# A change to a kernel

A Trainium2 kernel in Tile for eight cores. Each change is traced through the code before it is run; then its result is given, and at the end why.

## The inputs

From the reference program:

~~~python
kernel_name = 'mk_adj_preln_d2_adj_64_eb52b3'
_drawn_inputs = setup_float32
def setup_float32(seed: int = 0):
    np.random.seed(seed)
    _w = jnp.asarray
    def _rec_inputs():
        import jax
        import jax.numpy as jnp
        _gk = jax.random.key(0)
        x = -0.006082 + 1.001 * jax.random.normal(jax.random.fold_in(_gk, 1), (128, 128, 64), jnp.float32)
        _a = jax.random.bernoulli(jax.random.fold_in(_gk, 2), 0.0625, (128, 128, 128))
        _a = jnp.logical_or(_a, jnp.swapaxes(_a, -1, -2))
        _a = jnp.logical_or(_a, jnp.eye(128, dtype=bool))
        _af = _a.astype(jnp.float32)
        _af = _af * jax.random.uniform(jax.random.fold_in(_gk, 3), (128, 128, 128), jnp.float32, 0.05, 4.42607)
        adj = _af
        return x, adj
    x, adj = _rec_inputs()
    def _L0_gnn_setup():
        import jax, jax.numpy as jnp
        import numpy as np
        key = jax.random.key(0)
        ks = jax.random.split(key, 6)
        B, N, F, H, O = (2, 512, 64, 192, 64)
        x = jax.random.normal(ks[0], (B, N, F), dtype=jnp.float32)
        adj = jax.random.normal(ks[1], (B, N, N), dtype=jnp.float32)
        W1 = jax.random.normal(ks[2], (2 * F, H), dtype=jnp.float32) * (1.0 / np.sqrt(2 * F))
        b1 = jax.random.normal(ks[3], (H,), dtype=jnp.float32) * 0.02
        W2 = jax.random.normal(ks[4], (H, O), dtype=jnp.float32) * (1.0 / np.sqrt(H))
        b2 = jax.random.normal(ks[5], (O,), dtype=jnp.float32) * 0.02
        return {'x': x, 'adj': adj, 'W1': W1, 'b1': b1, 'W2': W2, 'b2': b2}
    _L0_gnn_all = _L0_gnn_setup()
    _L0_gnn_in = {k: v for k, v in _L0_gnn_all.items() if k in ('W1', 'b1', 'W2', 'b2', )}
    del _L0_gnn_all
    def _L1_gnn_setup():
        import jax, jax.numpy as jnp
        import numpy as np
        B, N, F_IN, F_OUT = (32, 2048, 64, 64)
        key = jax.random.key(0)
        k1, k2, k3 = jax.random.split(key, 3)
        vertices = jax.random.normal(k1, (B, N, F_IN), dtype=jnp.float32)
        g_mat = jax.random.uniform(k2, (B, N, N), dtype=jnp.float32)
        W = jax.random.normal(k3, (F_OUT, F_IN), dtype=jnp.float32) * (1.0 / np.sqrt(F_IN))
        return {'vertices': vertices, 'g_mat': g_mat, 'W': W}
    _L1_gnn_all = _L1_gnn_setup()
    _L1_gnn_in = {k: v for k, v in _L1_gnn_all.items() if k in ('W', )}
    del _L1_gnn_all
    return {
        "x": x,
        "adj": adj,
        "L0_gnn_W1": _L0_gnn_in["W1"],
        "L0_gnn_b1": _L0_gnn_in["b1"],
        "L0_gnn_W2": _L0_gnn_in["W2"],
        "L0_gnn_b2": _L0_gnn_in["b2"],
        "L1_gnn_W": _L1_gnn_in["W"],
    }
def setup_float32(seed=0):
    import zlib
    import numpy as np
    out = dict(_drawn_inputs(seed))
    spreads = {}
    factors = {}
    for name, (base, spread) in spreads.items():
        noise = np.random.default_rng([zlib.crc32(name.encode()), seed]).standard_normal(out[name].shape)
        drawn = base * np.exp(spread * noise) if base else spread * noise
        out[name] = jnp.asarray(drawn.astype(out[name].dtype))
    for name, factor in factors.items():
        out[name] = (out[name] * factor).astype(out[name].dtype)
    return out
def setup_inputs():
    return {k: jnp.asarray(v).astype(jnp.bfloat16) for k, v in setup_float32(0).items()}
~~~

## The kernel

This version passes the check below.

~~~python
from contextlib import ExitStack
import concourse.bass as bass
from concourse import mybir
from concourse.masks import make_identity, make_upper_triangular
BF = mybir.dt.bfloat16
F32 = mybir.dt.float32
ALU = mybir.AluOpType
ACTF = mybir.ActivationFunctionType
ENG = mybir.EngineType
NG = 16
NP = 8
F = 64
H = 192
T0 = 19
EB = 128
NON = 512.0
GROUPS = [[0], [1, 2], [3, 4], [5, 6], [7]]
SLOTG = [[0], [1, 2], [3, 4], [5, 6, 7]]
POOLT = ()
STEP = 1600.0
LAG = 3
FBP = 5
XH = T0 // 2
CHUNKS = ["A0", "B0", "A1", "B1", "XA", "XB", "L"]
LAST = ["A0", "A1", "XA", "L", "B0", "B1", "XB"]
def input_shard_spec():
    s = ("core_a", "core_b", "hbm")
    return {"x": (s, None, None), "adj": (s, None, None)}
def kernel(tc, ins, outs):
    nc = tc.nc
    x, adj, out = ins["x"], ins["adj"], outs[0]
    w1, b1, w2, b2, wl1 = (ins[k] for k in ("L0_gnn_W1", "L0_gnn_b1", "L0_gnn_W2", "L0_gnn_b2", "L1_gnn_W"))
    mm = nc.tensor.matmul
    kw = dict(skip_group_check=True)
    act = nc.scalar.activation
    dve, pool = nc.vector, nc.gpsimd
    with ExitStack() as es:
        cst = es.enter_context(tc.sbuf_pool(name="cst", bufs=1))
        wk = es.enter_context(tc.sbuf_pool(name="wk", bufs=2))
        wk3 = es.enter_context(tc.sbuf_pool(name="wk3", bufs=3))
        ev = es.enter_context(tc.sbuf_pool(name="ev", bufs=4))
        pg = es.enter_context(tc.psum_pool(name="pg", bufs=2))
        pa = es.enter_context(tc.psum_pool(name="pa", bufs=1))
        pm = es.enter_context(tc.psum_pool(name="pm", bufs=3))
        A = cst.tile([128, NG, 128], BF, name="A")
        X = cst.tile([128, NG, F], BF, name="X")
        W1 = cst.tile([128, 2, H], BF, name="W1")
        W2t = cst.tile([128, F], BF, name="W2t")
        W2bd = cst.tile([128, 128], BF, name="W2bd")
        Wn = cst.tile([128, 128], BF, name="Wn")
        b22 = cst.tile([128, 256], BF, name="b22")
        b1b = cst.tile([128, 448], BF, name="b1b")
        h2s = [cst.tile([128, 192], BF, name=f"h2_{k}") for k in range(3)]
        b1T = cst.tile([128, 256], BF, name="b1T")
        W2x = cst.tile([128, F], BF, name="W2x")
        RC = cst.tile([128, 448], BF, name="RC")
        RN = cst.tile([128, 448], BF, name="RN")
        LP = cst.tile([128, 512], BF, name="LP")
        b1r = cst.tile([128, H], BF, name="b1r")
        VC = cst.tile([128, 128], BF, name="VC")
        ident = cst.tile([128, 128], BF, name="ident")
        tri = cst.tile([128, 128], BF, name="tri")
        stri = cst.tile([128, 128], BF, name="stri")
        trb = cst.tile([128, 128], BF, name="trb")
        iot = cst.tile([128, EB], F32, name="iot")
        iob = cst.tile([128, EB], F32, name="iob")
        o128 = cst.tile([128, 128], BF, name="o128")
        epsc = cst.tile([128, 1], F32, name="epsc")
        zero = cst.tile([128, 1], F32, name="zero")
        wz = cst.tile([128, 128], BF, name="wz")
        warm = cst.tile([128, 1], F32, name="warm")
        mhalf = cst.tile([128, NG], F32, name="mhalf")
        m128 = cst.tile([128, 128], BF, name="m128")
        one = cst.tile([128, 1], BF, name="one")
        S1 = cst.tile([128, H], BF, name="S1")
        W1bT = cst.tile([128, 256], BF, name="W1bT")
        WTbd = cst.tile([128, 128], BF, name="WTbd")
        XR = cst.tile([128, NG, F], F32, name="XR")
        adjT = cst.tile([128, NG * 128], BF, name="adjT")
        RK = cst.tile([128, NG * 128], BF, name="RK")
        mk = cst.tile([128, NG * 128], BF, name="mk")
        mvx = cst.tile([128, NG, 2], F32, name="mvx")
        rsx = cst.tile([128, NG], F32, name="rsx")
        mks = cst.tile([128, NG * 128], BF, name="mks")
        nem = cst.tile([128, NG * 128], BF, name="nem")
        ones = cst.tile([128, 128], BF, name="ones")
        t0c = cst.tile([128, 1], F32, name="t0c")
        offs = cst.tile([128, 2, NG], F32, name="offs")
        offb = cst.tile([128, NG], BF, name="offb")
        E8 = [cst.tile([128, 8, 2, F], BF, name=f"E8_{p}") for p in range(NP - 1)]
        E8 += [cst.tile([128, 8, F], BF, name=f"E8_{NP - 1}{g}") for g in range(2)]
        def adj_load(eng, a, b):
            eng.dma_start(out=A[:, a:b, :], in_=adj[a:b].rearrange("g j k -> j g k"))
        def x_load(eng, a, b):
            eng.dma_start(out=X[:, a:b, :], in_=x[a:b].rearrange("g j f -> j g f"))
        def gcols(g, n=1):
            return slice(g * 128, (g + n) * 128)
        clock = {"now": 0.0, "pool": 4000.0}
        def on_pool(ns):
            clock["pool"] = max(clock["pool"], clock["now"]) + ns
            return clock["pool"] + 400.0
        def layernorm_stats(xin, n, tag, quick=None):
            st = wk3.tile([128, n, 6], F32, name=f"st{tag}")
            mv = wk3.tile([128, n, 2], F32, name=f"mv{tag}")
            for g in range(n):
                dve.bn_stats(out=st[:, g, :], in_=xin[:, g, :])
            for g in range(n):
                dve.bn_aggr(out=mv[:, g, :], in_=st[:, g, :])
            rs = wk3.tile([128, n], F32, name=f"rs{tag}")
            if quick is not None:
                act(rs[:], mv[:, :, 1], ACTF.Sqrt, bias=epsc[:])
                dve.tensor_tensor(quick[:], xin, mv[:, :, 0:1].broadcast_to([128, 2, F]), op=ALU.subtract)
                dve.reciprocal(rs[:], rs[:])
            else:
                pool.tensor_scalar(rs[:], mv[:, :, 1], 1e-5, None, op0=ALU.add)
                pool.tensor_tensor(rs[:], rs[:], mhalf[:, 0:n], op=ALU.pow)
            return mv, rs
        def ranks(grp):
            g0, n = 2 * grp[0], 2 * len(grp)
            c = gcols(g0, n)
            yield "P"
            pt = pm.tile([128, n * 128], BF, name="pt", tag="mp")
            for g in range(n):
                nc.tensor.transpose(pt[:, gcols(g)], A[:, g0 + g, :], ident[:])
            yield "E"
            if g0:
                act(adjT[:, c], pt[:], ACTF.Copy)
                yield "E"
            dve.tensor_scalar(mk[:, c], adjT[:, c] if g0 else pt[:], 0.0, None, op0=ALU.is_gt)
            yield "P"
            pr = pm.tile([128, n * 128], F32, name="pr", tag="mp")
            mm(pr[:], lhsT=trb[:], rhs=mk[:, c], start=True, stop=True)
            yield "E"
            act(RK[:, c], pr[:], ACTF.Copy, bias=NON)
            if not g0:
                yield "E"
                act(adjT[:, c], pt[:], ACTF.Copy)
            yield "E"
            dve.tensor_scalar(mks[:, c], RK[:, c], float(T0), None, op0=ALU.is_lt)
        def degrees(g0, n):
            yield "P"
            pd = pm.tile([128, n], F32, name="pd", tag="mp")
            for g in range(n):
                mm(pd[:, g : g + 1], lhsT=mk[:, gcols(g0 + g)], rhs=one[:], start=(g == 0), stop=True, **kw)
            yield "E"
            ov = wk.tile([128, n], BF, name="ov")
            dve.tensor_scalar(ov[:], pd[:], float(-T0), 0.0, op0=ALU.add, op1=ALU.max)
            yield "P"
            pf = pm.tile([128, 2, n], F32, name="pf", tag="mp")
            mm(pf[:, 0, :], lhsT=stri[:], rhs=ov[:], start=True, stop=True, **kw)
            mm(pf[:, 1, :], lhsT=tri[:], rhs=ov[:], start=False, stop=True, **kw)
            yield "E"
            act(offs[:, :, g0 : g0 + n], pf[:], ACTF.Copy)
            pool.tensor_copy(offb[:, g0 : g0 + n], offs[:, 0, g0 : g0 + n])
        def overflow_edges(grp, lohi, lob, res, pfx="", RK=RK):
            g0, n = 2 * grp[0], 2 * len(grp)
            pl = cst if pfx else wk
            yield "P"
            pk = pm.tile([128, n * 128], BF, name="pk", tag="mp")
            for g in range(n):
                nc.tensor.transpose(pk[:, gcols(g)], RK[:, gcols(g0 + g)], ident[:])
            yield "E"
            rkN = pl.tile([128, n, 128], BF, name=pfx + "rkN")
            act(rkN[:].rearrange("p g k -> p (g k)"), pk[:], ACTF.Copy)
            jl = pl.tile([128, n, EB], BF, name=pfx + "jl")
            jh = pl.tile([128, n, EB], BF, name=pfx + "jh")
            J = pl.tile([128, n, EB], BF, name=pfx + "J")
            for g in range(n):
                for k, t in ((0, jl), (1, jh)):
                    pool.tensor_scalar(t[:, g, :], iot[:], lohi[:, k, g0 + g : g0 + g + 1], None, op0=ALU.is_ge)
                pool.tensor_tensor(J[:, g, :], jl[:, g, :], jh[:, g, :], op=ALU.subtract)
                wake = on_pool(1480)
                yield "E"
            yield wake + 1200.0
            yield "P"
            pj = pm.tile([128, n * 128], BF, name="pj", tag="mp")
            for g in range(n):
                nc.tensor.transpose(pj[:, gcols(g)], J[:, g, :], ident[:])
            yield "E"
            JT = pl.tile([128, n, 128], BF, name=pfx + "JT")
            act(JT[:].rearrange("p g j -> p (g j)"), pj[:], ACTF.Copy)
            yield "P"
            pq = pm.tile([128, n, EB], F32, name="pq", tag="mp")
            for g in range(n):
                mm(pq[:, g, :], lhsT=rkN[:, g, :], rhs=J[:, g, :], start=(g == 0), stop=False, **kw)
                mm(pq[:, g, :], lhsT=lob[:, g0 + g : g0 + g + 1].broadcast_to([128, 128]), rhs=J[:, g, :], start=False, stop=True, **kw)
            yield "E"
            K = pl.tile([128, n, EB], BF, name=pfx + "K")
            dve.tensor_tensor(K[:], pq[:], iob[:].unsqueeze(1).broadcast_to([128, n, EB]), op=ALU.is_equal)
            for i, p in enumerate(grp):
                res[p] = (J, JT, K, 2 * i)
        def moments(g0, n, quick=False):
            yield "E"
            st = wk.tile([128, n, 6], F32, name="sta")
            for g in range(0, n, 2):
                if g:
                    yield "E"
                m = min(g + 2, n)
                for u in range(g, m):
                    dve.bn_stats(out=st[:, u, :], in_=X[:, g0 + u, :])
                for u in range(g, m):
                    dve.bn_aggr(out=mvx[:, g0 + u, :], in_=st[:, u, :])
            c = slice(g0, g0 + n)
            if quick:
                act(rsx[:, c], mvx[:, c, 1], ACTF.Sqrt, bias=epsc[:])
                yield "E"
                dve.reciprocal(rsx[:, c], rsx[:, c])
                return
            pool.tensor_scalar(rsx[:, c], mvx[:, c, 1], 1e-5, None, op0=ALU.add)
            pool.tensor_tensor(rsx[:, c], rsx[:, c], mhalf[:, 0:n], op=ALU.pow)
            on_pool(900)
        def nodes(p, res, pfx="", X=X, mvx=mvx, rsx=rsx):
            pl = cst if pfx else wk3
            yield "E"
            u = slice(2 * p, 2 * p + 2)
            hn = pl.tile([128, 2, F], BF, name=pfx + "hn")
            if p > 1:
                xm = pl.tile([128, 2, F], F32, name="xma")
                pool.tensor_tensor(xm[:], X[:, u, :], mvx[:, u, 0:1].broadcast_to([128, 2, F]), op=ALU.subtract)
                pool.tensor_tensor(hn[:], xm[:], rsx[:, u].unsqueeze(2).broadcast_to([128, 2, F]), op=ALU.mult)
                yield on_pool(800)
            else:
                for g in range(2):
                    dve.tensor_scalar(hn[:, g, :], X[:, 2 * p + g, :], mvx[:, 2 * p + g, 0:1], rsx[:, 2 * p + g : 2 * p + g + 1], op0=ALU.subtract, op1=ALU.mult)
            yield "P"
            ph = pm.tile([128, 128], BF, name="ph", tag="mp")
            nc.tensor.transpose(ph[:], hn[:].rearrange("p g f -> p (g f)"), ident[:])
            def bias():
                pc = pm.tile([128, 448], F32, name="pc", tag="mp")
                mm(pc[:], lhsT=m128[:], rhs=b1b[:], start=True, stop=False)
                return pc
            late = p >= 3
            pc = bias() if p == 0 and not pfx else None
            yield "E"
            hT = pl.tile([128, 128], BF, name=pfx + "hT")
            dve.tensor_scalar(hT[:], ph[:], 0.0, None, op0=ALU.max)
            yield "P"
            if late:
                pc = pm.tile([128, 448], F32, name="pc", tag="mp")
                mm(pc[:], lhsT=hT[:], rhs=RC[:], start=True, stop=True)
            else:
                pc = pc or bias()
                mm(pc[:], lhsT=hT[:], rhs=RC[:], start=False, stop=True)
            yield "E"
            C = pl.tile([128, 448], BF, name=pfx + "C")
            if late:
                dve.tensor_tensor(C[:], pc[:], b1b[:], op=ALU.subtract)
            else:
                act(C[:], pc[:], ACTF.Copy)
            d = res.setdefault(p, {})
            d["C"], d["hT"] = C, hT
            if not pfx:
                yield "P"
                pat = pm.tile([128, 512], F32, name="pat", tag="mp")
                for b in range(4):
                    mm(pat[:, gcols(b)], lhsT=LP[:, gcols(b)], rhs=hT[:], start=True, stop=True, **kw)
                yield "E"
                aT = pl.tile([128, 512], BF, name="aT")
                act(aT[:], pat[:], ACTF.Copy)
                d["aT"] = aT
            yield "P"
            pan = pm.tile([128, 448], F32, name="pan", tag="mp")
            mm(pan[:], lhsT=hT[:], rhs=RN[:], start=True, stop=True)
            yield "E"
            AN = pl.tile([128, 448], BF, name=pfx + "AN")
            act(AN[:], pan[:], ACTF.Copy)
            if not pfx:
                ra = pl.tile([128, 512], BF, name="ra")
                dve.tensor_scalar(ra[:], aT[:], -1.0, 0.0, op0=ALU.mult, op1=ALU.min)
                d["ra"] = ra
            d["AN"] = AN
        def overflow_add(p, ovf, nd, acc, pfx=""):
            J, JT, K, o = ovf[p]
            C, AN = nd[p]["C"], nd[p]["AN"]
            pl = cst if pfx else wk
            yield "P"
            pe = pm.tile([128, 384], F32, name="pe", tag="mp")
            for g in range(2):
                mm(pe[:, gcols(g)], lhsT=C[:, gcols(g)], rhs=K[:, o + g, :], start=(g == 0), stop=False, **kw)
                mm(pe[:, gcols(g)], lhsT=AN[:, gcols(g)], rhs=J[:, o + g, :], start=False, stop=True, **kw)
            for M, oh in ((C, K), (AN, J)):
                for g in range(2):
                    mm(pe[:, 256:384], lhsT=M[:, 256 + 64 * g : 384 + 64 * g], rhs=oh[:, o + g, :], start=False, stop=(M is AN and g == 1), **kw)
            yield "E"
            RO = pl.tile([128, 384], BF, name=pfx + "RO")
            act(RO[:], pe[:], ACTF.Relu, scale=-1.0)
            yield "P"
            py = pm.tile([128, 256], F32, name="py", tag="mp")
            mm(py[:, 0:64], lhsT=RO[:, 0:128], rhs=W2t[:], start=True, stop=False, **kw)
            mm(py[:, 64:128], lhsT=RO[:, 128:256], rhs=W2t[:], start=False, stop=False, **kw)
            mm(py[:, 0:128], lhsT=RO[:, 256:384], rhs=W2bd[:], start=False, stop=True, **kw)
            late = p >= 3
            mm(py[:, 128:256], lhsT=nd[p]["hT"][:], rhs=VC[:], start=False, stop=late, **kw)
            if not late:
                mm(py[:], lhsT=o128[:], rhs=b22[:], start=False, stop=True, **kw)
            yield "E"
            YD = pl.tile([128, 256], BF, name=pfx + "YD")
            if late:
                dve.tensor_tensor(YD[:], py[:], b22[:], op=ALU.add)
            else:
                act(YD[:], py[:], ACTF.Copy)
            Y = YD[:, 0:128]
            if pfx:
                yield "P"
                fa = pm.tile([128, 128], F32, name="fa", tag="mp")
                for g in range(2):
                    mm(fa[:, g * F : (g + 1) * F], lhsT=JT[:, o + g, :], rhs=Y[:, g * F : (g + 1) * F], start=(g == 0), stop=True, **kw)
                yield "E"
                dve.tensor_tensor(acc[p], fa[:].rearrange("p (g f) -> p g f", g=2), acc[p], op=ALU.add)
            else:
                nd[p]["YD"] = YD
        def overflow_sum(p, ovf, nd, acc):
            JT, o = ovf[p][1], ovf[p][3]
            YD, rz = nd[p]["YD"], nd[p]["rz"]
            yield nd[p]["rzt"]
            yield "P"
            late = p in based
            a = pm.tile([128, 128], F32, name="late", tag="mp") if late else None
            for g in range(2):
                o1, o2 = slice(g * F, (g + 1) * F), slice(128 + g * F, 128 + (g + 1) * F)
                t, first = (a[:, o1], g == 0) if late else target(p, g)
                mm(t, lhsT=JT[:, o + g, :], rhs=YD[:, o1], start=first, stop=False, **kw)
                mm(t, lhsT=mks[:, gcols(2 * p + g)], rhs=YD[:, o2], start=False, stop=False, **kw)
                mm(t, lhsT=rz[:, gcols(2 * g)], rhs=W2t[:], start=False, stop=False, **kw)
                mm(t, lhsT=rz[:, gcols(2 * g + 1)], rhs=W2bd[:, 0:64], start=False, stop=late, **kw)
            if late:
                yield "E"
                to_base(p, a)
        def empties(grp):
            c = gcols(2 * grp[0], 2 * len(grp))
            yield "P"
            pn = pm.tile([128, 256 * len(grp)], F32, name="pn", tag="mp")
            mm(pn[:], lhsT=ones[:], rhs=mk[:, c], start=True, stop=True)
            yield "E"
            act(nem[:, c], pn[:], ACTF.Relu, bias=t0c[:], scale=-1.0)
        def empty_slots(p, nd):
            yield "E"
            rz = wk3.tile([128, 512], BF, name="rz")
            v = [t.rearrange("p (g a j) -> p g a j", g=2, a=2) for t in (rz[:], nd[p]["ra"][:])]
            n = nem[:, gcols(2 * p, 2)].rearrange("p (g j) -> p g j", g=2).unsqueeze(2).broadcast_to([128, 2, 2, 128])
            pool.tensor_tensor(v[0], v[1], n, op=ALU.mult)
            nd[p]["rz"], nd[p]["rzt"] = rz, on_pool(1200)
        def run(gen):
            for _ in gen:
                pass
        mx = []
        def fallback_count():
            allo = cst.tile([128, 1], F32, name="allo")
            dve.tensor_reduce(allo[:], offs[:, 1, :], axis=mybir.AxisListType.X, op=ALU.max)
            mxi = cst.tile([128, 1], mybir.dt.int32, name="mxi")
            dve.tensor_copy(mxi[:], allo[:])
            mx.append(mxi)
        def fallback():
            m = nc.values_load(mx[0][127:128, 0:1], min_val=0, max_val=128 * 128)
            with tc.If(m > EB, preferred_fallthrough_block=False):
                lohi = cst.tile([128, 2, 2], F32, name="lohi")
                lob = cst.tile([128, 2], BF, name="lob")
                fX = cst.tile([128, 2, F], BF, name="fX")
                fmv = cst.tile([128, 2, 2], F32, name="fmv")
                frs = cst.tile([128, 2], F32, name="frs")
                fRK = cst.tile([128, 256], BF, name="fRK")
                fS = cst.tile([128, 2, F], F32, name="fS")
                RKg = RK[:].rearrange("p (g j) -> p g j", g=NG)
                with tc.For_i(0, NG, 2) as g:
                    two = bass.ds(g, 2)
                    dve.tensor_copy(lohi[:], offs[:, :, two])
                    dve.tensor_copy(fX[:], X[:, two, :])
                    dve.tensor_copy(fmv[:], mvx[:, two, :])
                    dve.tensor_copy(frs[:], rsx[:, two])
                    dve.tensor_copy(fRK[:].rearrange("p (g j) -> p g j", g=2), RKg[:, two, :])
                    dve.memset(fS[:], 0.0)
                    with tc.For_i(EB, m, EB):
                        dve.tensor_scalar(lohi[:], lohi[:], float(-EB), None, op0=ALU.add)
                        dve.tensor_copy(lob[:], lohi[:, 0, :])
                        fo, fn = {}, {}
                        run(overflow_edges([0], lohi, lob, fo, "f", fRK))
                        run(nodes(0, fn, "f", fX, fmv, frs))
                        run(overflow_add(0, fo, fn, {0: fS[:]}, "f"))
                    dve.tensor_tensor(XR[:, two, :], XR[:, two, :], fS[:], op=ALU.add)
        def to_base(p, a):
            xr = XR[:, 2 * p : 2 * p + 2, :]
            dve.tensor_tensor(xr, a[:].rearrange("p (g f) -> p g f", g=2), xr, op=ALU.add)
        def tail(p, cc):
            xr = XR[:, 2 * p : 2 * p + 2, :]
            yield "E"
            last = p == NP - 1
            xm = wk3.tile([128, 2, F], F32, name="xm")
            mv, rs = layernorm_stats(xr, 2, "b", xm if last else None)
            h2 = h2s[p % 3]
            if not last:
                pool.tensor_tensor(xm[:], xr, mv[:, :, 0:1].broadcast_to([128, 2, F]), op=ALU.subtract)
                yield on_pool(1300) + 900.0
                yield "E"
            dve.scalar_tensor_tensor(h2[:].rearrange("p (a f) -> p a f", f=F)[:, 0:3:2, :], xm[:], 0.0, rs[:].unsqueeze(2).broadcast_to([128, 2, F]), op0=ALU.max, op1=ALU.mult)
            yield "P"
            pg2 = pm.tile([128, 128], F32, name="pg2", tag="mp")
            for g in range(2):
                mm(pg2[:], lhsT=h2[:, 64 * g : 64 * g + 128], rhs=adjT[:, gcols(2 * p + g)], start=(g == 0), stop=(g == 1))
            yield "E"
            agT = wk3.tile([128, 128], BF, name="agT")
            act(agT[:], pg2[:], ACTF.Copy)
            yield "P"
            po = pm.tile([128, 128], F32, name="po", tag="mp")
            mm(po[:], lhsT=agT[:], rhs=WTbd[:], start=True, stop=True, **kw)
            yield "E"
            y = cst.tile([128, 2, F], BF, name=f"y{p}")
            dve.tensor_tensor(y[:], po[:].rearrange("p (g f) -> p g f", g=2), xr, op=ALU.add)
            cc.remote_dma_broadcast_einops(E8[p][:], y[:], remote_sem=cc.sems[p], repeat="R p g f -> S p R g f")
        def tail_last(g, cc):
            xr = XR[:, NG - 2 + g, :]
            yield "E"
            dve.tensor_tensor(xr, acc[NP - 1, g][:, g * F : (g + 1) * F], xr, op=ALU.add)
            st = wk.tile([128, 6], F32, name="st1")
            mv = wk.tile([128, 2], F32, name="mv1")
            dve.bn_stats(out=st[:], in_=xr)
            dve.bn_aggr(out=mv[:], in_=st[:])
            yield "E"
            rs = wk.tile([128, 1], F32, name="rs1")
            act(rs[:], mv[:, 1:2], ACTF.Sqrt, bias=epsc[:])
            xm = wk.tile([128, F], F32, name="xm1")
            dve.tensor_scalar(xm[:], xr, mv[:, 0:1], 0.0, op0=ALU.subtract, op1=ALU.max)
            yield "E"
            dve.reciprocal(rs[:], rs[:])
            h2 = wk.tile([128, F], BF, name="h21")
            dve.tensor_scalar(h2[:], xm[:], rs[:], None, op0=ALU.mult)
            yield "P"
            pg2 = pm.tile([64, 128], F32, name="pg2", tag="mp")
            mm(pg2[:], lhsT=h2[:], rhs=adjT[:, gcols(NG - 2 + g)], start=True, stop=True)
            yield "E"
            agT = wk.tile([64, 128], BF, name="agT1")
            act(agT[:], pg2[:], ACTF.Copy)
            yield "P"
            po = pm.tile([128, F], F32, name="po", tag="mp")
            mm(po[:], lhsT=agT[:], rhs=WTbd[0:64, 0:64], start=True, stop=True, **kw)
            yield "E"
            y = cst.tile([128, F], BF, name=f"y{NP - 1}{g}")
            dve.tensor_tensor(y[:], po[:], xr, op=ALU.add)
            cc.remote_dma_broadcast_einops(E8[NP - 1 + g][:], y[:], remote_sem=cc.sems[NP - 1 + g], repeat="R p f -> S p R f")
        G = {}
        gdone = {}
        of_pair = {p: gi for gi, grp in enumerate(GROUPS) for p in grp}
        slotg = {p: gi for gi, grp in enumerate(SLOTG) for p in grp}
        def slot(gi, t):
            grp = SLOTG[gi]
            n = 256 * len(grp)
            if gi not in G:
                G[gi] = wk.tile([128, T0, n], BF, name="G")
            rk = RK[:, 256 * grp[0] : 256 * grp[0] + n]
            (pool if gi and t in POOLT else dve).tensor_scalar(G[gi][:, t, :], rk, float(t), None, op0=ALU.is_equal)
            gdone[gi] = t + 1
        def slots_upto(gi, t):
            for u in range(gdone.get(gi, 0), t):
                slot(gi, u)
        acc, nd, ovf, based = {}, {}, {}, set()
        def gather(p, ch):
            gi = slotg[p]
            slots_upto(gi, {"0": 8, "1": 16, "A": 2 * XH, "B": 2 * XH, "L": T0}[ch[-1]])
            j0 = 256 * SLOTG[gi].index(p)
            C = nd[p]["C"]
            gp = pg.tile([128, 8, 128], F32, name="gp")
            px = None
            def gsl(g, u, m):
                return G[gi][:, u : u + m, j0 + g * 128 : j0 + (g + 1) * 128]
            def halves(dst, g, u, m):
                cx = C[:, 256 + 128 * g : 320 + 128 * g]
                for k in range(2):
                    mm(dst(k), lhsT=cx, rhs=gsl(g, u + k * XH, m), start=True, stop=True, **kw)
            if ch == "L":
                for g in range(2):
                    mm(gp[:, 4 * g : 4 * g + 3, :], lhsT=C[:, gcols(g)], rhs=gsl(g, 16, 3), start=True, stop=True, **kw)
                for g in range(2):
                    halves(lambda k: gp[64 * k : 64 * k + 64, 4 * g + 3, :], g, 8, 1)
                px = pm.tile([128, 128], F32, name="px", tag="mp")
                for g in range(2):
                    mm(px[64 * g : 64 * g + 64, :], lhsT=C[:, 256 + 128 * g : 320 + 128 * g], rhs=gsl(g, T0 - 1, 1), start=True, stop=True, **kw)
            elif ch[0] == "X":
                for u in (0, 4):
                    halves(lambda k: gp[64 * k : 64 * k + 64, u : u + 4, :], "AB".index(ch[1]), u, 4)
            else:
                g, t0 = "AB".index(ch[0]), 8 * int(ch[1])
                for u in (0, 4):
                    mm(gp[:, u : u + 4, :], lhsT=C[:, gcols(g)], rhs=gsl(g, t0 + u, 4), start=True, stop=True, **kw)
            return gp, px
        def evac(p, ch, gp):
            gp, px = gp
            if (p, ch) == (NP - 1, LAST[-1]):
                Et = [ev.tile([128, 4, 128], BF, name="Eh") for _ in range(2)]
                for k, e in enumerate(Et):
                    act(e[:], gp[:, 4 * k : 4 * k + 4, :], ACTF.Copy)
                return Et, None
            Et = ev.tile([128, 8, 128], BF, name="E")
            act(Et[:], gp[:], ACTF.Copy)
            return Et, px
        def slotmax(p, ch, Et):
            Et, Rm = Et
            aT = nd[p]["aT"]
            if isinstance(Et, list):
                R = [ev.tile([128, 4, 128], BF, name="Rh") for _ in range(2)]
                for e, r in zip(Et, R):
                    dve.tensor_tensor(r[:], e[:], aT[:, gcols(3)].unsqueeze(1).broadcast_to([128, 4, 128]), op=ALU.max)
                return R, None
            R = ev.tile([128, 8, 128], BF, name="R")
            if ch == "L":
                a4 = aT[:].rearrange("p (a j) -> p a j", a=4)
                R4, E4 = (t[:].rearrange("p (g u) j -> p g u j", g=2)[:, :, 0:3, :] for t in (R, Et))
                dve.tensor_tensor(R4, E4, a4[:, 0:4:2, :].unsqueeze(2).broadcast_to([128, 2, 3, 128]), op=ALU.max)
                dve.tensor_tensor(R[:, 3:8:4, :], Et[:, 3:8:4, :], a4[:, 1:4:2, :], op=ALU.max)
            else:
                b = {"A": 0, "B": 2}.get(ch[0], 1 if ch == "XA" else 3)
                dve.tensor_tensor(R[:], Et[:], aT[:, gcols(b)].unsqueeze(1).broadcast_to([128, 8, 128]), op=ALU.max)
            return R, Rm
        def lastmax(p, px):
            aT = nd[p]["aT"]
            Rm = wk.tile([128, 128], BF, name="Rm")
            for g in range(2):
                h = slice(64 * g, 64 * g + 64)
                dve.tensor_tensor(Rm[h, :], px[h, :], aT[h, gcols(2 * g + 1)], op=ALU.max)
            return Rm
        def target(p, g):
            k = p if p < NP - 1 else (p, g)
            first = k not in acc
            if first:
                acc[k] = pa.tile([128, 128], F32, name="acc", tag="acc") if k in (p, (p, 0)) else pm.tile([128, 128], F32, name="accB", tag="mp")
            return acc[k][:, g * F : (g + 1) * F], first
        def slotsum(p, ch, R):
            R, Rm = R
            for u in range(8):
                if ch == "L":
                    g, w = u // 4, W2x if u % 4 == 3 else W2t
                elif ch[0] == "X":
                    g, w = "AB".index(ch[1]), W2x
                else:
                    g, w = "AB".index(ch[0]), W2t
                t, first = target(p, g)
                mm(t, lhsT=R[u // 4][:, u % 4, :] if isinstance(R, list) else R[:, u, :], rhs=w[:], start=first, stop=False, **kw)
            if Rm is not None and p < NP - 1:
                mm(acc[p][:], lhsT=Rm[:], rhs=W2bd[:], start=False, stop=False, **kw)
            elif Rm is not None:
                for g in range(2):
                    mm(target(p, g)[0], lhsT=Rm[:], rhs=W2bd[:, g * F : (g + 1) * F], start=False, stop=False, **kw)
        def keep_busy(n):
            wp = pa.tile([128, 128], F32, name="wp", tag="acc")
            for _ in range(n):
                mm(wp[:], lhsT=wz[:], rhs=wz[:], start=True, stop=True, **kw)
        order = {ENG.PE, ENG.Activation, ENG.DVE, ENG.Pool}
        with tc.collective(replica_groups=[list(range(8))], shared_outs=[e[:] for e in E8], sems=len(E8)) as cc, tc.manual_schedule(engines=order):
            adj_load(nc.sync, 0, 2)
            x_load(nc.scalar, 0, 2)
            for d, eng in ((0, nc.sync), (64, nc.scalar)):
                eng.dma_start(out=W1[d : d + 64, :, :], in_=w1[:, :].rearrange("(a f) h -> f a h", a=2))
            make_identity(nc, ident[:])
            make_upper_triangular(nc, tri[:])
            dve.memset(wz[:], 0.0)
            keep_busy(18)
            dve.memset(zero[:], 0.0)
            dve.memset(epsc[:], 1e-5)
            dve.memset(Wn[:], 0.0)
            for t in (RC, LP):
                dve.memset(t[:], 0.0)
            act(warm[:], zero[:], ACTF.Sqrt, bias=epsc[:])
            nc.sync.dma_start(out=b1r[:], in_=b1[:].unsqueeze(0).broadcast_to([128, H]))
            adj_load(nc.sync, 2, 6)
            x_load(nc.sync, 2, 6)
            nc.sync.dma_start(out=W2t[:], in_=w2[0:128, :])
            for d in (0, 64):
                nc.sync.dma_start(out=W2x[d : d + 64, :], in_=w2[128:192, :])
            x_load(nc.sync, 6, 16)
            nc.sync.dma_start(out=b22[:, 0:128].rearrange("p (a f) -> p a f", a=2), in_=b2[:].unsqueeze(0).unsqueeze(0).broadcast_to([128, 2, F]))
            for d in (0, 64):
                nc.sync.dma_start(out=Wn[d : d + 64, d : d + 64], in_=wl1[:, :])
            adj_load(nc.sync, 6, 10)
            adj_load(nc.sync, 10, 16)
            dve.tensor_tensor(stri[:], tri[:], ident[:], op=ALU.subtract)
            dve.scalar_tensor_tensor(trb[:], ident[:], -NON, stri[:], op0=ALU.mult, op1=ALU.add)
            pool.memset(m128[:], -1.0 / 128.0)
            pool.memset(mhalf[:], -0.5)
            pool.memset(b1b[:, 320:384], 0.0)
            def upto(gen, k):
                for _ in range(k):
                    next(gen, None)
            rg, lg, ng = ranks(GROUPS[0]), moments(0, 2, True), nodes(0, nd)
            upto(rg, 1)
            upto(rg, 1)
            keep_busy(4)
            upto(rg, 2)
            keep_busy(8)
            for g in range(2):
                h = slice(64 * g, 64 * g + 64)
                pool.tensor_copy(b1b[:, gcols(g)], b1r[:, 0:128])
                pool.tensor_copy(b1b[:, 256 + 128 * g : 320 + 128 * g], b1r[:, 128:H])
            def rc(g):
                h = slice(64 * g, 64 * g + 64)
                act(RC[h, gcols(g)], W1[h, 1, 0:128], ACTF.Copy)
                act(RC[h, 256 + 128 * g : 320 + 128 * g], W1[h, 1, 128:H], ACTF.Copy)
            upto(lg, 2)
            upto(rg, 1)
            rc(0)
            rc(1)
            run(lg)
            upto(ng, 2)
            dve.tensor_tensor(S1[:], W1[:, 0, :], W1[:, 1, :], op=ALU.add)
            slots_upto(0, 2)
            upto(ng, 1)
            keep_busy(2)
            upto(ng, 2)
            slots_upto(0, 4)
            for g in range(2):
                h = slice(64 * g, 64 * g + 64)
                dve.tensor_copy(LP[h, gcols(2 * g)], S1[h, 0:128])
                dve.tensor_copy(LP[h, gcols(2 * g + 1)].rearrange("p (a f) -> p a f", a=2), S1[h, 128:H].unsqueeze(1).broadcast_to([64, 2, 64]))
            run(rg)
            pool.memset(RN[:], 0.0)
            pool.memset(o128[:], 1.0 / 128.0)
            pool.memset(one[:], 1.0)
            pool.memset(ones[:], 1.0)
            pool.memset(t0c[:], float(T0))
            for g in range(2):
                h = slice(64 * g, 64 * g + 64)
                pool.tensor_scalar(RN[h, gcols(g)], S1[h, 0:128], -1.0, None, op0=ALU.mult)
                pool.tensor_scalar(RN[h, 256 + 128 * g : 320 + 128 * g], S1[h, 128:H], -1.0, None, op0=ALU.mult)
            pool.iota(iot[:], pattern=[[1, EB]], base=0, channel_multiplier=0, allow_small_or_imprecise_dtypes=True)
            pool.iota(iob[:], pattern=[[1, EB]], base=T0, channel_multiplier=0, allow_small_or_imprecise_dtypes=True)
            pool.memset(W2bd[:], 0.0)
            pool.memset(VC[:], 0.0)
            for d in (0, 64):
                pool.tensor_copy(W2bd[d : d + 64, d : d + 64], W2x[d : d + 64, :])
            for t in h2s:
                pool.memset(t[:], 0.0)
            pool.dma_start(out=XR[:], in_=x.rearrange("g j f -> j g f"))
            slots_upto(0, 4)
            upto(ng, 2)
            upto(ng, 1)
            slots_upto(0, 8)
            def weights():
                yield "P"
                pw = pm.tile([128, 640], BF, name="pw", tag="mp")
                nc.tensor.transpose(pw[:, 384:512], b1r[:, 0:128], ident[:])
                nc.tensor.transpose(pw[0:64, 512:640], b1r[:, 128:H], ident[:])
                nc.tensor.transpose(pw[:, 0:128], W1[:, 1, 0:128], ident[:])
                nc.tensor.transpose(pw[0:64, 128:256], W1[:, 1, 128:H], ident[:])
                nc.tensor.transpose(pw[:, 256:384], Wn[:], ident[:])
                yield "E"
                act(W1bT[:, 0:128], pw[:, 0:128], ACTF.Copy)
                act(W1bT[0:64, 128:256], pw[0:64, 128:256], ACTF.Copy)
                act(WTbd[:], pw[:, 256:384], ACTF.Copy)
                dve.tensor_copy(b1T[:, 0:128], pw[:, 384:512])
                dve.tensor_copy(b1T[0:64, 128:256], pw[0:64, 512:640])
                yield "P"
                pv = pm.tile([128, 2, F], F32, name="pv", tag="mp")
                for k, wT in enumerate((W1bT, b1T)):
                    mm(pv[:, k, :], lhsT=wT[:, 0:128], rhs=W2t[:], start=(k == 0), stop=False, **kw)
                    mm(pv[:, k, :], lhsT=wT[0:64, 128:256], rhs=W2bd[0:64, 0:64], start=False, stop=True, **kw)
                yield "E"
                dve.tensor_tensor(b22[:, 128:256].rearrange("p (a f) -> p a f", a=2), pv[:, 1:2, :].broadcast_to([128, 2, F]), b22[:, 0:128].rearrange("p (a f) -> p a f", a=2), op=ALU.add)
                for d in (0, 64):
                    act(VC[d : d + 64, d : d + 64], pv[d : d + 64, 0, :], ACTF.Copy, scale=-1.0)
            side = []
            done = set()
            begun = set()
            def both(a, b):
                yield from a
                yield from b
            def add(key, gen, *needs):
                side.append([key, gen, None, needs])
            def ready(st):
                if not all(k in done for k in st[3]):
                    return None
                if st[2] is None:
                    st[2] = next(st[1])
                while isinstance(st[2], float) and st[2] <= clock["now"]:
                    st[2] = next(st[1])
                return st[2]
            def advance(st):
                st[2] = next(st[1], None)
                if st[2] is None:
                    side.remove(st)
                    done.add(st[0])
            def force(*keys):
                for st in list(side):
                    if st[0] in keys and st in side:
                        force(*st[3])
                        ready(st)
                        while st in side:
                            advance(st)
            def phase(ph, limit):
                k = 0
                tails = 0
                for st in list(side):
                    if k == limit:
                        break
                    if ready(st) == ph:
                        if st[0][0] == "t" and st[0] not in begun:
                            if tails:
                                continue
                            tails = 1
                            begun.add(st[0])
                        advance(st)
                        k += 1
            add("l1", moments(2, 2, True))
            add("r1", ranks(GROUPS[1]))
            add("n1", nodes(1, nd), "l1")
            side.append(["n0", ng, "P", ()])
            add("d0", degrees(0, 2))
            add("e0", overflow_edges(GROUPS[0], offs, offb, ovf), "d0")
            add("w", weights())
            add("q0", empties(GROUPS[0]), "e0")
            add("l2", moments(4, 2), "n0")
            add("d1", degrees(2, 4), "r1")
            add("e1", overflow_edges(GROUPS[1], offs, offb, ovf), "d1")
            add("r2", ranks(GROUPS[2]), "n1", "d1")
            add("d2", degrees(6, 4), "r2")
            add("q1", empties(GROUPS[1]), "a0")
            add("q2", empties(GROUPS[2]), "r2", "a1")
            add("e2", overflow_edges(GROUPS[2], offs, offb, ovf), "d2", "e1", "a0")
            flow = [(p, ch) for p in range(NP) for ch in (CHUNKS if p < NP - 1 else LAST)]
            N = len(flow)
            nchk = len(CHUNKS)
            gp, Et, R = {}, {}, {}
            for i in range(N + LAG):
                p, c = divmod(i, nchk)
                clock["now"] = STEP * i
                if i < N:
                    gi = of_pair[p]
                    if c == 0:
                        if p:
                            force(f"n{p}", *[f"r{of_pair[q]}" for q in SLOTG[slotg[p]]])
                        if p == 2:
                            add("r3", ranks(GROUPS[3]), "d2")
                            add("r4", ranks(GROUPS[4]), "r3")
                            add("d3", degrees(10, NG - 10), "r4")
                            add("q3", empties(GROUPS[3]), "r3", "a3")
                            add("q4", empties(GROUPS[4]), "r4", "a4")
                        if p == FBP:
                            fallback()
                            done.add("fb")
                        add(f"o{p}", overflow_add(p, ovf, nd, acc), f"e{gi}", f"n{p}", "w")
                        add(f"a{p}", overflow_sum(p, ovf, nd, acc), f"o{p}", f"s{p}", f"z{p}")
                        add(f"z{p}", empty_slots(p, nd), f"n{p}", f"q{gi}")
                        if 0 < p < NP - 1:
                            side.insert(0, [f"n{p + 1}", nodes(p + 1, nd), None, ("l2" if p == 1 else f"m{p + 1}",)])
                            if 1 < gi < len(GROUPS) - 1 and GROUPS[gi][0] == p:
                                add(f"e{gi + 1}", overflow_edges(GROUPS[gi + 1], offs, offb, ovf), "d3", f"e{gi}", f"a{p - 1}")
                    if c == 3 and 1 <= p < NP - 2:
                        add(f"m{p + 2}", moments(2 * p + 4, 2))
                    if p == FBP - 1 and c == 2:
                        force("d3")
                        fallback_count()
                    gp[i] = gather(*flow[i])
                phase("P", 3)
                if i >= LAG:
                    q, d = divmod(i - LAG, nchk)
                    slotsum(*flow[i - LAG], R.pop(i - LAG))
                    if d == 0:
                        done.add(f"s{q}")
                    if q == NP - 1 and d in (3, nchk - 1):
                        force(f"a{q}")
                        g = int(d > 3)
                        side.insert(0, [f"t{q}{g}", tail_last(g, cc), None, ("fb",)])
                    elif d == nchk - 1:
                        k = len([st for st in side if st[0][0] in "nt"])
                        side.insert(k, [f"t{q}", tail(q, cc), None, ("fb", f"a{q}", f"t{q - 3}") if q > 2 else ("fb", f"a{q}", "w")])
                if i < N:
                    Et[i] = evac(*flow[i], gp.pop(i))
                if 1 <= i <= N:
                    R[i - 1] = slotmax(*flow[i - 1], Et.pop(i - 1))
                if i >= LAG and d == nchk - 1 and q < NP - 1:
                    to_base(q, acc[q])
                    based.add(q)
                if i < N and Et[i][1] is not None:
                    Et[i] = Et[i][0], lastmax(p, Et[i][1])
                if p == 0:
                    slots_upto(0, 16 if c == 0 else T0)
                phase("E", 99)
                if i < N:
                    si = slotg[p]
                    grp = SLOTG[si]
                    if gdone[si] < T0:
                        slots_upto(si, min(T0, gdone[si] + 4))
                    elif si + 1 < len(SLOTG) and all(f"r{of_pair[q]}" in done for q in SLOTG[si + 1]):
                        k = (p - grp[0]) * nchk + c + 1
                        slots_upto(si + 1, min(gdone.get(si + 1, 0) + 4, -(-T0 * k // (nchk * len(grp)))))
            while side:
                clock["now"] += STEP
                phase("P", 3)
                phase("E", 99)
            ov = out.rearrange("(r g) j f -> j r g f", r=8)
            for k, e in enumerate(E8):
                cc.wait_inc(cc.sems[k], 16, acquire=[e[:]])
                if k < NP - 1:
                    for g in range(2):
                        nc.sync.dma_start(out=ov[:, :, 2 * k + g, :], in_=e[:, :, g, :])
                else:
                    nc.sync.dma_start(out=ov[:, :, NG - 1 - NP + k, :], in_=e[:])
~~~

## The check

Each version is built for the chip and then run in the instruction-level simulator with its race detector on. The run must end, and the outputs must be finite and agree with the reference within bounds. A version can fail by a data race, a semaphore race, a deadlock, NaN or inf, wrong values, a read of memory that it has not written, or a refusal by the build. The simulator fills memory that was never written with NaN and refuses most reads of bytes that still belong to an earlier tile. Tile gives a tile its slot at its first write; tiles of one tag take their slots in the order in which the code first writes them, while other ready work may be reordered; a deadlock over slots is found when the kernel is built.

## Change 1, to the kernel above

~~~diff
--- before.py
+++ after.py
@@ -352,7 +352,7 @@
             mx.append(mxi)
         def fallback():
             m = nc.values_load(mx[0][127:128, 0:1], min_val=0, max_val=128 * 128)
-            with tc.If(m > EB, preferred_fallthrough_block=False):
+            with tc.If(m > 32, preferred_fallthrough_block=False):
                 lohi = cst.tile([128, 2, 2], F32, name="lohi")
                 lob = cst.tile([128, 2], BF, name="lob")
                 fX = cst.tile([128, 2, F], BF, name="fX")
@@ -369,8 +369,8 @@
                     dve.tensor_copy(frs[:], rsx[:, two])
                     dve.tensor_copy(fRK[:].rearrange("p (g j) -> p g j", g=2), RKg[:, two, :])
                     dve.memset(fS[:], 0.0)
-                    with tc.For_i(EB, m, EB):
-                        dve.tensor_scalar(lohi[:], lohi[:], float(-EB), None, op0=ALU.add)
+                    with tc.For_i(32, m, 32):
+                        dve.tensor_scalar(lohi[:], lohi[:], -32.0, None, op0=ALU.add)
                         dve.tensor_copy(lob[:], lohi[:, 0, :])
                         fo, fn = {}, {}
                         run(overflow_edges([0], lohi, lob, fo, "f", fRK))
@@ -619,6 +619,7 @@
                 pool.tensor_scalar(RN[h, gcols(g)], S1[h, 0:128], -1.0, None, op0=ALU.mult)
                 pool.tensor_scalar(RN[h, 256 + 128 * g : 320 + 128 * g], S1[h, 128:H], -1.0, None, op0=ALU.mult)
             pool.iota(iot[:], pattern=[[1, EB]], base=0, channel_multiplier=0, allow_small_or_imprecise_dtypes=True)
+            pool.memset(iot[:, 32:128], -1000000.0)
             pool.iota(iob[:], pattern=[[1, EB]], base=T0, channel_multiplier=0, allow_small_or_imprecise_dtypes=True)
             pool.memset(W2bd[:], 0.0)
             pool.memset(VC[:], 0.0)
@@ -716,7 +717,10 @@
             N = len(flow)
             nchk = len(CHUNKS)
             gp, Et, R = {}, {}, {}
-            for i in range(N + LAG):
+            sums = {}
+            for k in range(N):
+                sums.setdefault(k + (LAG if k <= N - nchk else LAG - 1), []).append(k)
+            for i in range(N + LAG - 1):
                 p, c = divmod(i, nchk)
                 clock["now"] = STEP * i
                 if i < N:
@@ -746,10 +750,12 @@
                         force("d3")
                         fallback_count()
                     gp[i] = gather(*flow[i])
-                phase("P", 3)
-                if i >= LAG:
-                    q, d = divmod(i - LAG, nchk)
-                    slotsum(*flow[i - LAG], R.pop(i - LAG))
+                if i < N:
+                    phase("P", 3)
+                to_do = []
+                for j in sums.get(i, []):
+                    q, d = divmod(j, nchk)
+                    slotsum(*flow[j], R.pop(j))
                     if d == 0:
                         done.add(f"s{q}")
                     if q == NP - 1 and d in (3, nchk - 1):
@@ -759,11 +765,14 @@
                     elif d == nchk - 1:
                         k = len([st for st in side if st[0][0] in "nt"])
                         side.insert(k, [f"t{q}", tail(q, cc), None, ("fb", f"a{q}", f"t{q - 3}") if q > 2 else ("fb", f"a{q}", "w")])
+                        to_do.append(q)
+                if i >= N:
+                    phase("P", 3)
                 if i < N:
                     Et[i] = evac(*flow[i], gp.pop(i))
                 if 1 <= i <= N:
                     R[i - 1] = slotmax(*flow[i - 1], Et.pop(i - 1))
-                if i >= LAG and d == nchk - 1 and q < NP - 1:
+                for q in to_do:
                     to_base(q, acc[q])
                     based.add(q)
                 if i < N and Et[i][1] is not None:
~~~

### Trace

1. Hunks, in order.
 - `tc.If(m > EB` becomes `m > 32`: the gate on the fallback block, with `m` loaded from `mxi`.
 - `For_i(EB, m, EB)` becomes `For_i(32, m, 32)`, and the shift of `lohi` becomes -32.
 - `pool.memset(iot[:, 32:128], -1000000.0)` is added after the iota on `iot` (fp32 SBUF, columns 32 to 127).
 - A `sums` map gives each chunk its slotsum trip; the loop shrinks from `N + LAG` to `N + LAG - 1`.
 - `phase("P", 3)` stays before the sums for `i < N` and moves after them for `i >= N`; several sums may fall in one trip.
 - `to_do` replaces the condition on `i`, `d` and `q` for `to_base`. Touched: `acc`, `XR`, `R`, and the order of `pm` tiles near the end.

2. The `iot` memset. The operand is fp32 SBUF on Pool, which is legal. It overwrites bytes of the preceding iota on the same engine, partition by partition, and Tile records that write-after-write. In `overflow_edges`, `jl = iot >= lo` and `jh = iot >= hi`. At -1000000 both are 0 for any offset, which even after shifts cannot go below about -16384, so `J` is 0 in columns 32 to 127. `pq` is then 0 there and `iob` holds 51 to 146, so `K` is 0. Those columns give `RO = relu(0) = 0`. Their `YD` rows hold only bias terms and meet zero rows of `JT`. The main path therefore handles overflow edges 0 to 31 of each graph and nothing else: consistent.

3. Window arithmetic in the fallback. On its first trip `lohi` is offs-32, so `e` in 0..31 stands for edges 32..63; the second trip covers 64..95. `pq = rank + lo - 32*trip` is compared with `19 + e`. Non-edges carry ranks of at least 512, far from 146. `lob` is bf16 and integers below 256 are exact. No edge is counted twice or skipped.

4. How often is the block entered? Two draws at 0.0625 made symmetric give an edge probability of 1 - 0.9375^2 = 0.121, so a row has about 1 + 127*0.121 = 16.4 edges with deviation about 3.7. Mean excess over `T0 = 19` is about 0.5 per row, or some 66 per graph. A core takes the largest of 16 graphs, so `m` is near 90. `m > 128` is a rare event, and `m > 32` is true on every core. The change makes a branch that was normally skipped run everywhere, so everything it reads needs a writer before it.

5. What does the block read? Indexed by `g`: `offs`, `X`, `mvx`, `rsx`, `RK`, `XR`, for every `g` in `For_i(0, NG, 2)`, namely 0, 2, ..., 14. It is issued at `if p == FBP: fallback()` with `c == 0`, so p = 5 and i = 35.
 - `offs` and `RK`: `force("d3")` at p = 4, c = 2 pulls in r4, r3 and d2 through the needs. `degrees(10, NG - 10)` covers graphs 10 to 15. Written.
 - `X` is loaded by `x_load(nc.sync, 6, 16)` and the earlier loads. `XR` is loaded by the Pool DMA. Written.

6. `mvx` and `rsx`: which graphs have moments by i = 35? `lg` covers 0 and 1, `l1` covers 2 and 3, `l2` covers 4 and 5. The rest come from `if c == 3 and 1 <= p < NP - 2: add(f"m{p + 2}", moments(2 * p + 4, 2))`:
 - p = 1, i = 10: graphs 6, 7.
 - p = 2, i = 17: graphs 8, 9.
 - p = 3, i = 24: graphs 10, 11.
 - p = 4, i = 31: graphs 12, 13; a two-graph `moments` yields "E" once and then runs through in that trip's `phase("E", 99)`.
 - p = 5, i = 38: graphs 14, 15.
 The last lies three trips after the fallback. Does some other line write `mvx[:, 14:16]` sooner? `moments` is the only writer of `mvx` and `rsx`; no memset touches them, and neither `d3` nor `fallback_count` needs `m7`.

7. Could scheduling move `m7` forward? The code is inside `tc.manual_schedule(engines=order)` with DVE and Pool in `order`, and an If block is a discrete unit. Its reads are traced first, so the later write is a write-after-read and waits. The read comes first on every schedule.

8. Following the values at g = 14: `dve.tensor_copy(fmv[:], mvx[:, two, :])` and the copy into `frs` take bytes of a once-allocated `cst` tile that nothing has written, so they carry the NaN fill. `nodes(0, fn, "f", fX, fmv, frs)` takes the DVE branch as p = 0: `hn = (X - NaN) * NaN`, which is NaN. The transpose carries it to `ph`. Whether `max(NaN, 0)` in `hT` cleans it is not stated by the Trainium skill, but NaN is already in `fmv`, `frs`, `hn` and `ph`. If it survives, it goes through `C` and `fa` into `fS`, `XR[:, 14:16]` and the output. The inner loop need not run for NaN to reach `fmv`. The tile is not another tile's leftover, so the earlier-tile refusal is not what applies.

9. Earlier trips of the block, g = 0 to 12: is there an earlier failure? `pe` opens its bank with `start=(g == 0)`, and later groups use clear bits on disjoint columns. That matches the Trainium skill's PSUM page: the first_mm flag only on the first matmul of that bank and quadrant, and later groups on their own columns overwrite. `b1b`, `m128`, `VC`, `b22` and `W2bd` were all filled long before. No fault is found there.

10. The tail loop: N = 56, chunks up to k = 49 run at k + 3 and chunks from 50 at k + 2. Trip 52 runs k = 49 and 50; trip 57 runs k = 55, the last of `range(58)`. `R[50]` is made at i = 51, and `R[55]` at i = 56: each before its use. `s7` is marked done at k = 49, before `force("a7")` at k = 52 (i = 54). `to_do` gets q = 0 to 6 only, since q = 7 with d = 6 takes the first branch; `to_base` follows the same sums as before. The moved phase only reorders side steps after N. Closed.

11. Weighing: the window arithmetic and the shortened tail hold. The certain fault is that the now-taken fallback reads moments of graphs 14 and 15 at i = 35 while their only writer is issued at i = 38. With NaN fill, the forecast is NaN on the way, with a flagged read of unwritten memory as the neighbouring label.

Verdict before the run: it produces NaN or inf (chance of passing: 5 in 100).

### Result

The version read memory that it had not written, or went out of bounds.

~~~text
concourse.bass_interp.WorkerFailure: Worker process crashed during simulation: 1 (exit code 1), 2 (exit code 1), 3 (exit code 1), 4 (exit code 1), 5 (exit code 1), 6 (exit code 1), 7 (exit code 1), 8 (exit code 1)
Worker 1 raised RuntimeError: Attempt to read data for sbuf tensor mvx_154 (id: 45) accessed memory that's uninitialized
(The other workers' errors are in this exception's `raised`, and on stderr.)
~~~

## Trying a fix

Steps 6 and 8 found this fault: `mvx_154` is the tile `mvx`, whose graphs 14 and 15 the fallback copies at i = 35, while `m7` comes at i = 38. The message stops at that read. The repair tried here issues `m7` before `fallback()`, beside `m6`.

~~~diff
--- before.py
+++ after.py
@@ -745,6 +745,7 @@
                             if 1 < gi < len(GROUPS) - 1 and GROUPS[gi][0] == p:
                                 add(f"e{gi + 1}", overflow_edges(GROUPS[gi + 1], offs, offb, ovf), "d3", f"e{gi}", f"a{p - 1}")
-                    if c == 3 and 1 <= p < NP - 2:
-                        add(f"m{p + 2}", moments(2 * p + 4, 2))
+                    if c == 3 and 1 <= p < FBP:
+                        for u in range(p + 2, NP if p == FBP - 1 else p + 3):
+                            add(f"m{u}", moments(2 * u, 2))
                     if p == FBP - 1 and c == 2:
                         force("d3")
~~~

At i = 31 both `m6` and `m7` are added and finish in that trip's `phase("E", 99)`, so `mvx` and `rsx` are whole before i = 35, and `n7` still finds its key. Both use tag `sta`, which has two slots, and no PSUM. The extra 900 on the Pool clock may shift later side steps a little. Wrong values from the fallback or from the shortened tail could still have been hidden, but the recounted window arithmetic and sums hold. Chance of passing: 85 in 100.

The patched version passed the check.

The run bears out the fault and the forecast; the patched version was not run on a chip. The patch cures the fault: both slices have their writer before the block, which still opens at 32. It gives up the later slot of `m7`, now trip 31 instead of 38, so that work shares a trip with `m6`. Setting `FBP = 6` would be another place, with `fallback()` at trip 42 and the tails of pairs 0 to 4 held until then; that was not run.

## Why change 1 failed

The rule comes from the message and the stated check: a copy's read of SBUF that nothing has written is refused, however its value would be used. Before the change the gate `m > EB` protected these lines by skipping the block; the slices were just as late then, and the kernel would have made the same read for m > 128.

By the code a chip would be harmed too: leftover SBUF bytes would serve as mean and scale for graphs 14 and 15 and reach `XR` wherever they have overflow edges beyond the first 32 (not run).

The trace in hindsight. The cause was reached, but the outcome was not the one forecast: the trace named NaN, and the run stopped at the read itself. Step 6 decided it. False are step 8, "so they carry the NaN fill", and step 11, "the forecast is NaN on the way": the simulator raises on the uninitialized read before any copy carries NaN onward. The sentences of step 8 that put NaN in `fmv`, `frs`, `hn` and `ph` fall with it. Step 2's "Their `YD` rows hold only bias terms" is true only of columns 0 to 127, the ones that `JT` multiplies; columns 128 to 255 also hold the per-node product of `hT` and `VC`, so the sentence is false as written, though its conclusion stands.

Step 4's m near 90 is an estimate. The message of worker 1 shows m > 32 on its core, and the crashes of the other seven, whose messages are not printed, point the same way. The kernel before the change, which passed and would make the same read for m > 128, supports m of at most 128 on each core. The window arithmetic of step 3 and the shortened tail of step 10 are in the patched version, which passed, so those doubts are settled for the simulator and these inputs.

To carry over. When a change makes a normally skipped branch run, list every buffer the branch reads over its whole loop range and find each writer's issue point relative to the branch. An unwritten slice that a copy reads in an SBUF tile that is allocated once should be forecast as a refused read, not as NaN.
